# A change to a kernel

A Trainium2 kernel in Tile for eight cores. Each change is traced through the code before it is run; then its result is given, and at the end why.

## The inputs

From the reference program:

~~~python
kernel_name = 'mk_xattn_seq_d1_seqx_r4_e1c75d'
_drawn_inputs = setup_float32
def setup_float32(seed: int=0):
    np.random.seed(seed)
    _w = jnp.asarray
    def _rec_inputs():
        import jax
        import jax.numpy as jnp
        _rk = jax.random.key(0)
        x = -0.0002928 + 1 * jax.random.normal(jax.random.fold_in(_rk, 1), (128, 128, 256), jnp.float32)
        _lenS = 128 - jax.random.randint(jax.random.fold_in(_rk, 7), (128,), 0, max(1, 128 // 4) + 1, jnp.int32)
        _lenS2 = 128 - jax.random.randint(jax.random.fold_in(_rk, 8), (128,), 0, max(1, 128 // 4) + 1, jnp.int32)
        _ctx_1024P = jax.random.normal(jax.random.fold_in(_rk, 11), (128, 16, 256), jnp.float32)
        _ctx_1024c = jax.random.dirichlet(jax.random.fold_in(_rk, 511), 0.3 * jnp.ones((16,), jnp.float32), (128, 128))
        _ctx_1024t = jnp.einsum('bsk,bkd->bsd', _ctx_1024c, _ctx_1024P)
        _ctx_1024t = _ctx_1024t * jax.lax.rsqrt(jnp.mean(jnp.square(_ctx_1024t)) + 1e-12) * 0.953939
        ctx_1024 = -1.39393e-06 + 0.999914 * (_ctx_1024t + 0.3 * jax.random.normal(jax.random.fold_in(_rk, 611), (128, 128, 256), jnp.float32))
        return (x, ctx_1024)
    x, ctx_1024 = _rec_inputs()
    def _L0_xattn_setup():
        import jax, jax.numpy as jnp
        import numpy as np
        B, S, H, N_HEAD = (2, 512, 256, 16)
        NEG = float(-2 ** 32 + 1)
        EPS = 1e-08
        key = jax.random.key(0)
        ks = jax.random.split(key, 11)
        sc = 0.02
        return {'queries': jax.random.normal(ks[0], (B, S, H), dtype=jnp.float32), 'keys': jax.random.normal(ks[1], (B, S, H), dtype=jnp.float32), 'values': jax.random.normal(ks[2], (B, S, H), dtype=jnp.float32), 'Wq': jax.random.normal(ks[3], (H, H), dtype=jnp.float32) * sc, 'bq': jax.random.normal(ks[4], (H,), dtype=jnp.float32) * sc, 'Wk': jax.random.normal(ks[5], (H, H), dtype=jnp.float32) * sc, 'bk': jax.random.normal(ks[6], (H,), dtype=jnp.float32) * sc, 'Wv': jax.random.normal(ks[7], (H, H), dtype=jnp.float32) * sc, 'bv': jax.random.normal(ks[8], (H,), dtype=jnp.float32) * sc, 'Wo': jax.random.normal(ks[9], (H, H), dtype=jnp.float32) * sc, 'bo': jax.random.normal(ks[10], (H,), dtype=jnp.float32) * sc}
    _L0_xattn_all = _L0_xattn_setup()
    _L0_xattn_in = {k: v for k, v in _L0_xattn_all.items() if k in ('Wq', 'bq', 'Wk', 'bk', 'Wv', 'bv', 'Wo', 'bo')}
    del _L0_xattn_all
    return {'x': x, 'ctx_1024': ctx_1024, 'L0_xattn_Wq': _L0_xattn_in['Wq'], 'L0_xattn_bq': _L0_xattn_in['bq'], 'L0_xattn_Wk': _L0_xattn_in['Wk'], 'L0_xattn_bk': _L0_xattn_in['bk'], 'L0_xattn_Wv': _L0_xattn_in['Wv'], 'L0_xattn_bv': _L0_xattn_in['bv'], 'L0_xattn_Wo': _L0_xattn_in['Wo'], 'L0_xattn_bo': _L0_xattn_in['bo']}
def setup_float32(seed=0):
    import zlib
    import numpy as np
    out = dict(_drawn_inputs(seed))
    spreads = {}
    factors = {'ctx_1024': 3.093,
     'L0_xattn_Wq': 8.0,
     'L0_xattn_bq': 8.0,
     'L0_xattn_Wk': 8.0,
     'L0_xattn_bk': 49.5,
     'L0_xattn_Wv': 3.049,
     'L0_xattn_bv': 21.733,
     'L0_xattn_bo': 4.191}
    for name, (base, spread) in spreads.items():
        noise = np.random.default_rng([zlib.crc32(name.encode()), seed]).standard_normal(out[name].shape)
        drawn = base * np.exp(spread * noise) if base else spread * noise
        out[name] = jnp.asarray(drawn.astype(out[name].dtype))
    for name, factor in factors.items():
        out[name] = (out[name] * factor).astype(out[name].dtype)
    return out
def setup_inputs():
    return {k: jnp.asarray(v).astype(jnp.bfloat16) for k, v in setup_float32(0).items()}
~~~

## The kernel

This version passes the check below.

~~~python
import contextlib
from concourse import bass, mybir
from concourse.libnrt import (
    PhysicalAddress,
    get_dma_mask_from_physical,
    logical_to_physical_core_id,
)
from concourse.masks import make_identity
F32 = mybir.dt.float32
BF16 = mybir.dt.bfloat16
U32 = mybir.dt.uint32
ACT = mybir.ActivationFunctionType
ALU = mybir.AluOpType
NB = 16
NF = NB * 256 + 2
C0 = 76.0
NEG = -2.0 ** 32
RLO, RHI = 1e-35, 1e34
KS = 2.0 ** -103
PIECES = [(2 * i, 2 * i + 2) for i in range(4)] + [(i, i + 1) for i in range(8, 16)]
def input_shard_spec():
    return {}
def kernel(tc, ins, outs):
    nc = tc.nc
    x, ctx = ins["x"], ins["ctx_1024"]
    out = outs[0]
    with contextlib.ExitStack() as es, contextlib.ExitStack() as fast:
        cst = es.enter_context(tc.sbuf_pool(name="cst", bufs=1))
        big = es.enter_context(tc.sbuf_pool(name="big", bufs=1))
        wk = es.enter_context(tc.sbuf_pool(name="wk", bufs=2))
        wp = es.enter_context(tc.sbuf_pool(name="wp", bufs=8))
        pS = fast.enter_context(tc.psum_pool(name="pS", bufs=2))
        pR = fast.enter_context(tc.psum_pool(name="pR", bufs=2))
        pO = fast.enter_context(tc.psum_pool(name="pO", bufs=2))
        xs = big.tile([128, NB, 256], BF16, name="xs")
        cs = big.tile([128, NB, 256], BF16, name="cs")
        res = big.tile([128, NF], BF16, name="res")
        gat = big.tile([128, 7, NF], BF16, name="gat")
        nc.gpsimd.memset(gat[:, :, NB * 256:NF], 0.0)
        W = {n: cst.tile([128, 2, 256], BF16, name="w" + n) for n in ("Wk", "Wq", "Wv", "Wo")}
        def loadw(eng, n):
            eng.dma_start(out=W[n][:], in_=ins["L0_xattn_" + n].rearrange("(c p) f -> p c f", p=128))
        bcol = cst.tile([128, 3, 2], BF16, name="bcol")
        def loadb(eng, i, n):
            eng.dma_start(out=bcol[:, i, :], in_=ins["L0_xattn_" + n].rearrange("(c p) -> p c", p=128), allow_slow_non_contiguous=True)
        def loadx(rank, b0, b1):
            src = slice(rank * NB + b0, rank * NB + b1)
            nc.sync.dma_start(out=cs[:, b0:b1, :], in_=ctx[src].rearrange("b p f -> p b f"))
            nc.sync.dma_start(out=xs[:, b0:b1, :], in_=x[src].rearrange("b p f -> p b f"))
        bor = cst.tile([1, 256], BF16, name="bor")
        nbv = cst.tile([128, 256], BF16, name="nbv")
        for arm in tc.SwitchCoreId([mybir.EngineType.SP, mybir.EngineType.Activation], n=256):
            rank = arm.logical % 8
            loadw(nc.scalar, "Wk")
            loadx(rank, 0, 2)
            loadw(nc.scalar, "Wq")
            loadb(nc.sync, 1, "bk")
            loadb(nc.sync, 0, "bq")
            loadw(nc.scalar, "Wo")
            loadb(nc.scalar, 2, "bv")
            nc.scalar.dma_start(out=bor[:], in_=ins["L0_xattn_bo"][None, :])
            loadx(rank, 2, 4)
            loadw(nc.sync, "Wv")
            nc.sync.dma_start(out=nbv[:], in_=ins["L0_xattn_bv"][None, :].broadcast_to([128, 256]))
            for b0 in (4, 8, 12):
                loadx(rank, b0, b0 + 4)
        wo = W["Wo"]
        mbias = cst.tile([128, 1], F32, name="mbias")
        nc.vector.memset(mbias[:], -C0)
        nc.scalar.preload_act_table_set("natural_log_exp_and_others")
        zero = cst.tile([128, 512], BF16, name="zero")
        nc.vector.memset(zero[:].bitcast(U32), 0)
        ident = cst.tile([128, 128], BF16, name="ident")
        make_identity(nc, ident[:])
        par = cst.tile([128, 2], F32, name="par")
        hm = cst.tile([128, 8, 16], F32, name="hm")
        nc.gpsimd.memset(hm[:], 0.0)
        nc.gpsimd.affine_select(hm[:], hm[:], pattern=[[16, 8], [1, 16]], compare_op=ALU.not_equal, fill=1.0, base=0, channel_multiplier=-1)
        nc.vector.tensor_reduce(par[:], hm[:].rearrange("p (m s) i -> p s m i", s=2), axis=mybir.AxisListType.XY, op=ALU.add)
        Vx = []
        for i in range(3):
            v = cst.tile([128, 2, 16, 17], BF16, name=f"vx{i}")
            nc.gpsimd.memset(v[:, :, :, 16:17], 1.0)
            Vx.append(v)
        half = cst.tile([128, 4], F32, name="half")
        nc.gpsimd.memset(half[:], 0.5)
        one = cst.tile([128, 1], BF16, name="one")
        nc.gpsimd.memset(one[:], KS)
        fl = cst.tile([128, 4], F32, name="fl")
        bad = cst.tile([1, 1], mybir.dt.int32, name="bad")
        e1 = cst.tile([128, 1], BF16, name="e1")
        nc.gpsimd.memset(e1[:], 1.0)
        tri = cst.tile([128, 4, 128], BF16, name="tri")
        nc.gpsimd.memset(tri[:], 0.0)
        nc.gpsimd.affine_select(tri[:], tri[:], pattern=[[0, 4], [1, 128]], compare_op=ALU.is_ge, fill=NEG, base=0, channel_multiplier=-1)
        bqf = cst.tile([128, 2], F32, name="bqf")
        bkf = cst.tile([128, 2], F32, name="bkf")
        Rall = cst.tile([128, 16, 17], F32, name="Rall")
        bY = cst.tile([128, 256], BF16, name="bY")
        e2 = cst.tile([128, 128], BF16, name="e2")
        nc.gpsimd.memset(bY[:], 0.0)
        nc.gpsimd.memset(e2[:], 0.0)
        nc.gpsimd.memset(e2[0:1], 1.0)
        nc.gpsimd.memset(e2[32:33], 1.0)
        bf = cst.tile([1, 256], F32, name="bf")
        bh = cst.tile([1, 256], F32, name="bh")
        def biasprep():
            pb = pR.tile([128, 512], F32, name="rot")
            for c in range(2):
                nc.tensor.matmul(pb[0:1, 0:256], lhsT=bcol[:, 2, c:c + 1], rhs=wo[:, c, :], start=c == 0, stop=c == 1)
            nc.vector.tensor_tensor(bf[:], pb[0:1, 0:256], bor[:], op=ALU.add)
            nc.vector.tensor_copy(bY[0:1, :], bf[:])
        def biaslow():
            nc.vector.tensor_tensor(bh[:], bf[:], bY[0:1, :], op=ALU.subtract)
            nc.vector.tensor_copy(bY[32:33, :], bh[:])
        T, KT, QT, Qz, P, S, ps, On, OT, po, rrs, mvs, sds, st6s = ({} for _ in range(14))
        def warm_pe(n):
            for i in range(n):
                w = pO.tile([128, 512], F32, name="po")
                nc.tensor.matmul(w[:, 0:256], lhsT=zero[:, 0:128], rhs=zero[:, 0:256], start=True, stop=True)
        def warm_rot(n):
            w = pR.tile([128, 2, 256], F32, name="rot")
            for i in range(n):
                nc.tensor.matmul(w[:, i % 2, :], lhsT=zero[:, 0:128], rhs=zero[:, 0:256], start=True, stop=True)
        def t_first(i, s):
            pt = pR.tile([128, 2, 2, 256], BF16, name="rot")
            for b in range(2):
                for c in range(2):
                    nc.tensor.transpose(pt[:, i, c, b * 128:(b + 1) * 128], s[:, b, c * 128:(c + 1) * 128], ident[:])
            nc.vector.tensor_copy(T[0][:, i].bitcast(U32), pt[:, i].bitcast(U32))
        def t_pe(p):
            ps["T", p] = pt = pR.tile([128, 2, 2, 256], BF16, name="rot")
            for i, s in enumerate((cs, xs)):
                for b in range(2):
                    for c in range(2):
                        nc.tensor.transpose(pt[:, i, c, b * 128:(b + 1) * 128], s[:, 2 * p + b, c * 128:(c + 1) * 128], ident[:])
        def t_copy(p):
            T[p] = t = wk.tile([128, 2, 2, 256], BF16, name="T", bufs=4)
            nc.vector.tensor_copy(t[:].bitcast(U32), ps.pop(("T", p))[:].bitcast(U32))
        def proj(p, i, w):
            ps[w, p] = a = pR.tile([128, 2, 256], F32, name="rot")
            for oc in range(2):
                oo = slice(oc * 128, (oc + 1) * 128)
                for ic in range(2):
                    nc.tensor.matmul(a[:, oc, :], lhsT=W[w][:, ic, oo], rhs=T[p][:, i, ic, :], start=ic == 0, stop=ic == 1)
        def k_pe(p):
            proj(p, 0, "Wk")
        def q_pe(p):
            proj(p, 1, "Wq")
        def k_dve(p, oc=0):
            if p not in KT:
                KT[p] = wk.tile([128, 2, 256], BF16, name="KT", bufs=4)
            nc.vector.tensor_scalar(KT[p][:, oc, :], ps["Wk", p][:, oc, :], bkf[:, oc:oc + 1], 0.0, op0=ALU.add, op1=ALU.max)
        def k_act(p):
            nc.scalar.activation(KT[p][:, 1, :], ps["Wk", p][:, 1, :], ACT.Relu, bias=bkf[:, 1:2])
        def q_relu(p):
            a = ps.pop(("Wq", p))
            QT[p] = wk.tile([128, 2, 256], BF16, name="QT")
            for oc in range(2):
                nc.scalar.activation(QT[p][:, oc, :], a[:, oc, :], ACT.Relu, bias=bqf[:, oc:oc + 1])
        def q_z(p):
            Qz[p] = wk.tile([128, 2, 2, 256], BF16, name="Qz", bufs=4)
            for s in range(2):
                nc.vector.tensor_scalar(Qz[p][:, s], QT[p][:], par[:, s:s + 1], None, op0=ALU.mult)
        def v_pe(p):
            ps["Wv", p] = a = pR.tile([128, 2, 256], F32, name="rot")
            for b in range(2):
                tb = slice(b * 128, (b + 1) * 128)
                for ic in range(2):
                    nc.tensor.matmul(a[:, b, :], lhsT=T[p][:, 0, ic, tb], rhs=W["Wv"][:, ic, :], start=ic == 0, stop=ic == 1)
        def v_evac(p):
            a = ps.pop(("Wv", p))
            nb = nbv[:].rearrange("p (h d) -> p h d", d=16)[:, None, :, :].to_broadcast([128, 2, 16, 16])
            nc.vector.tensor_tensor(Vx[p % 3][:, :, :, 0:16], a[:].rearrange("p b (h d) -> p b h d", d=16), nb, op=ALU.max)
        def s_pe(e, mask=False):
            B, hf = e // 2, e % 2
            p, tb = B // 2, slice((B % 2) * 128, (B % 2 + 1) * 128)
            S[e] = s_ = pS.tile([128, 2, 2, 2, 128], F32, name="st")
            if mask:
                for jj in range(2):
                    nc.tensor.matmul(s_[:, jj], lhsT=ident[:], rhs=tri[:], start=True, stop=False)
            for oc in range(2):
                for jj in range(2):
                    j = hf * 2 + jj
                    pr = slice(32 * j, 32 * j + 32)
                    nc.tensor.matmul(s_[:, jj, oc], lhsT=KT[p][pr, oc, tb], rhs=Qz[p][pr, :, oc, tb], start=not mask, stop=not mask or oc == 1)
        def exp(e, mask=True):
            P[e] = p = wp.tile([128, 2, 2, 2, 128], BF16, name="P")
            nc.scalar.activation(p[:], S.pop(e)[:], ACT.Exp, bias=mbias[:], scale=0.25)
            if not mask:
                return
            pm = p[:].rearrange("p j o s q -> p (j o s) q")
            nc.gpsimd.affine_select(pm, pm, pattern=[[0, 8], [1, 128]], compare_op=ALU.is_ge, fill=0.0, base=0, channel_multiplier=-1)
        def pv_pe(B):
            p, b = B // 2, B % 2
            po[B] = o = pO.tile([128, 512], F32, name="po") if B < 15 else pR.tile([128, 512], F32, name="rot")
            for c in range(2):
                nc.tensor.matmul(o[:, 272:273], lhsT=KT[p][:, c, b * 128:(b + 1) * 128], rhs=one[:], start=c == 0, stop=c == 1)
            for hf in range(2):
                for oc in range(2):
                    for jj in range(2):
                        for s in range(2):
                            h = oc * 8 + (hf * 2 + jj) * 2 + s
                            nc.tensor.matmul(o[:, h:h + 257:16], lhsT=P[2 * B + hf][:, jj, oc, s, :], rhs=Vx[p % 3][:, b, h, :], start=True, stop=True)
        def o_recip(B):
            nc.vector.reciprocal(Rall[:, B], po[B][:, 256:273])
        def o_norm(B):
            On[B] = wk.tile([128, 16, 16], BF16, name="On")
            nc.vector.tensor_tensor(On[B][:], po[B][:, 0:256].rearrange("p (d h) -> p h d", h=16),
                                    Rall[:, B, 0:16].rearrange("p (h o) -> p h o", o=1).to_broadcast([128, 16, 16]), op=ALU.mult)
        def o_tr(B):
            pt = po[B][:, 288:416].bitcast(BF16).rearrange("p (c q) -> p c q", c=2)
            ob = On[B][:].rearrange("p h d -> p (h d)")
            for c in range(2):
                nc.tensor.transpose(pt[:, c, :], ob[:, c * 128:(c + 1) * 128], ident[:])
        def o_copy_dve(B):
            OT[B] = wk.tile([128, 2, 128], BF16, name="OT")
            nc.vector.tensor_copy(OT[B][:].bitcast(U32).rearrange("p c q -> p (c q)"), po[B][:, 288:416].bitcast(U32))
        def o_copy(B):
            OT[B] = wk.tile([128, 2, 128], BF16, name="OT")
            nc.scalar.copy(OT[B][:], po[B][:, 288:416].bitcast(BF16).rearrange("p (c q) -> p c q", c=2))
        def y_pe(B):
            nc.tensor.matmul(po[B][:, 0:256], lhsT=e2[:], rhs=bY[:], start=True, stop=False)
            for c in range(2):
                nc.tensor.matmul(po[B][:, 0:256], lhsT=OT[B][:, c, :], rhs=wo[:, c, :], start=False, stop=c == 1)
        def resid(B):
            rrs[B] = wk.tile([128, 256], BF16, name="rr", bufs=6)
            nc.vector.scalar_tensor_tensor(rrs[B][:], po.pop(B)[:, 0:256], 0.0, xs[:, B, :], op0=ALU.max, op1=ALU.add)
        def stats(B):
            if B % 2 == 0:
                mvs[B // 2] = wk.tile([128, 2, 2], F32, name="mv", bufs=4)
            st6s[B] = wk.tile([128, 6], F32, name="st6")
            nc.vector.bn_stats(st6s[B][:], rrs[B][:])
        def aggr(B):
            nc.vector.bn_aggr(mvs[B // 2][:, B % 2, :], st6s[B][:])
        def pow_(p, b0=0, b1=2):
            if b0 == 0:
                sds[p] = wk.tile([128, 2], F32, name="sd")
            nc.gpsimd.tensor_tensor(sds[p][:, b0:b1], mvs[p][:, b0:b1, 1], half[:, b0:b1], op=ALU.pow)
        def sd_eps(p, b0=0, b1=2):
            sd = sds[p]
            nc.vector.tensor_scalar(sd[:, b0:b1], sd[:, b0:b1], (256.0 / 255.0) ** 0.5, 1e-8, op0=ALU.mult, op1=ALU.add)
        def sd_inv(p, b0=0, b1=2):
            nc.vector.reciprocal(sds[p][:, b0:b1], sds[p][:, b0:b1])
        def sd_act(B):
            p, b = B // 2, B % 2
            if b == 0:
                sds[p] = wk.tile([128, 2], F32, name="sd")
            sd = sds[p][:, b:b + 1]
            nc.scalar.activation(sd, mvs[p][:, b, 1:2], ACT.Ln, scale=256.0 / 255.0)
            nc.scalar.activation(sd, sd, ACT.Exp, scale=0.5)
        def sd_act_eps(B):
            sd = sds[B // 2][:, B % 2:B % 2 + 1]
            nc.vector.tensor_scalar(sd, sd, 1e-8, None, op0=ALU.add)
        def sd_act_inv(B):
            sd_inv(B // 2, B % 2, B % 2 + 1)
        def norm1(B):
            norm(B // 2, B % 2, B % 2 + 1)
        def norm(p, b0=0, b1=2):
            for b in range(b0, b1):
                nc.vector.tensor_scalar(res[:, (2 * p + b) * 256:(2 * p + b + 1) * 256], rrs[2 * p + b][:], mvs[p][:, b, 0:1], sds[p][:, b:b + 1], op0=ALU.subtract, op1=ALU.mult)
        def norm_act(B):
            p, b = B // 2, B % 2
            nb = wk.tile([128, 1], F32, name="nb")
            nc.vector.tensor_scalar(nb[:], mvs[p][:, b, 0:1], sds[p][:, b:b + 1], -1.0, op0=ALU.mult, op1=ALU.mult)
            nc.scalar.activation(res[:, B * 256:(B + 1) * 256], rrs[B][:], ACT.Identity, bias=nb[:], scale=sds[p][:, b:b + 1])
        def piece(end):
            for pi, (b0, b1) in enumerate(PIECES):
                if b1 == end:
                    send(tc, cc, pi, b0, b1, gat, res, out)
        def do(f, i, n, *more):
            if 0 <= i < n:
                f(i, *more)
        ENG = mybir.EngineType
        with (tc.collective(replica_groups=[list(range(8))], shared_outs=[gat[:]], sems=len(PIECES)) as cc,
              tc.manual_schedule(engines={ENG.PE, ENG.Activation, ENG.DVE, ENG.Pool})):
            last = 7
            T[0] = wk.tile([128, 2, 2, 256], BF16, name="T", bufs=4)
            warm_pe(8)
            t_first(0, cs)
            warm_pe(2)
            t_first(1, xs)
            warm_pe(1)
            nc.vector.tensor_copy(bkf[:], bcol[:, 1, :])
            nc.vector.tensor_copy(bqf[:], bcol[:, 0, :])
            k_pe(0)
            q_pe(0)
            q_relu(0)
            k_dve(0)
            k_dve(0, 1)
            q_z(0)
            biasprep()
            t_pe(1)
            s_pe(0)
            exp(0)
            s_pe(1)
            t_copy(1)
            biaslow()
            nc.vector.tensor_scalar(nbv[:], nbv[:], -1.0, None, op0=ALU.mult)
            k_pe(1)
            q_pe(1)
            exp(1)
            k_dve(1)
            k_dve(1, 1)
            q_relu(1)
            v_pe(0)
            q_z(1)
            v_evac(0)
            t_pe(2)
            for B in range(13):
                m = B // 2
                odd = B % 2
                e = 2 * B + 2
                do(o_recip, B - 1, 16)
                do(aggr, B - 3, 16)
                if not odd and m >= 2:
                    pow_(m - 2)
                do(o_norm, B - 1, 16)
                if odd and m >= 2:
                    norm(m - 2, 1, 2)
                    piece(2 * m - 2)
                do(o_copy, B - 2, 13)
                if odd:
                    do(k_act, m + 2, 8)
                if not odd and B:
                    do(q_relu, m + 1, 8)
                s_pe(e)
                exp(e)
                s_pe(e + 1)
                exp(e + 1)
                do(y_pe, B - 2, 16)
                if B == 0:
                    t_copy(2)
                    k_pe(2)
                    k_dve(2)
                    pv_pe(0)
                    t_pe(3)
                elif odd:
                    do(t_copy, m + 3, 8)
                    do(v_pe, m + 1, 8)
                    do(o_tr, B - 1, 16)
                    do(resid, B - 2, 16)
                    do(q_pe, m + 2, 8)
                    if m == 6:
                        warm_rot(4)
                    pv_pe(B)
                    do(stats, B - 2, 16)
                    do(v_evac, m + 1, 8)
                else:
                    do(k_pe, m + 2, 8)
                    if m == 6:
                        warm_rot(4)
                    do(resid, B - 2, 16)
                    do(o_tr, B - 1, 16)
                    do(q_z, m + 1, 8)
                    do(t_pe, m + 3, 8)
                    if m >= 5:
                        warm_rot(4)
                    if m >= 2:
                        sd_eps(m - 2)
                    pv_pe(B)
                    do(stats, B - 2, 16)
                    if m >= 2:
                        sd_inv(m - 2)
                    do(k_dve, m + 2, 8)
                    if m >= 2:
                        norm(m - 2, 0, 1)
                    if m == 6:
                        piece(9)
            o_recip(12)
            aggr(10)
            o_norm(12)
            norm(4, 1, 2)
            piece(10)
            o_copy(11)
            s_pe(28)
            exp(28)
            s_pe(29)
            sd_act(10)
            exp(29)
            y_pe(11)
            v_pe(7)
            o_tr(12)
            resid(11)
            s_pe(30)
            exp(30)
            pv_pe(13)
            stats(11)
            o_copy_dve(12)
            sd_act_eps(10)
            v_evac(7)
            o_recip(13)
            sd_act_inv(10)
            aggr(11)
            sd_act(11)
            o_norm(13)
            y_pe(12)
            s_pe(31, True)
            exp(31, False)
            resid(12)
            norm1(10)
            piece(11)
            o_tr(13)
            pv_pe(14)
            stats(12)
            o_copy_dve(13)
            aggr(12)
            sd_act(12)
            y_pe(13)
            o_recip(14)
            sd_act_eps(11)
            o_norm(14)
            o_tr(14)
            o_copy(14)
            resid(13)
            sd_act_inv(11)
            sd_act_eps(12)
            norm1(11)
            piece(12)
            pv_pe(15)
            o_recip(15)
            sd_act_inv(12)
            y_pe(14)
            o_norm(15)
            norm_act(12)
            piece(13)
            warm_rot(2)
            o_tr(15)
            resid(14)
            o_copy(15)
            stats(13)
            stats(14)
            aggr(13)
            sd_act(13)
            aggr(14)
            sd_act(14)
            y_pe(15)
            resid(15)
            sd_act_eps(13)
            stats(15)
            sd_act_inv(13)
            sd_act_eps(14)
            aggr(15)
            sd_act(15)
            sd_act_inv(14)
            norm1(13)
            piece(14)
            norm1(14)
            piece(15)
            sd_act_eps(15)
            nc.vector.tensor_reduce(fl[:, 0:1], Rall[:], axis=mybir.AxisListType.XY, op=ALU.min)
            sd_act_inv(15)
            nc.vector.tensor_reduce(fl[:, 1:2], Rall[:], axis=mybir.AxisListType.XY, op=ALU.max)
            norm1(15)
            nc.vector.tensor_scalar(fl[:, 0:1], fl[:, 0:1], RLO, None, op0=ALU.is_ge)
            nc.vector.scalar_tensor_tensor(fl[:, 2:3], fl[:, 1:2], RHI, fl[:, 0:1], op0=ALU.is_le, op1=ALU.mult)
            nc.vector.tensor_scalar(res[:, NB * 256:NF], fl[:, 2:3].to_broadcast([128, 2]), -1.0, 1.0, op0=ALU.mult, op1=ALU.add)
            piece(16)
            pf = pR.tile([128, 2, 256], F32, name="rot")
            nc.tensor.matmul(pf[0:1, 0, 0:1], lhsT=e1[:], rhs=res[:, NB * 256:NB * 256 + 1], start=True, stop=True)
            nc.tensor.matmul(pf[0:1, 0, 1:8], lhsT=e1[:], rhs=gat[:, :, NB * 256], start=True, stop=True)
            nc.vector.tensor_reduce(fl[0:1, 3:4], pf[0:1, 0, 0:8], axis=mybir.AxisListType.X, op=ALU.add)
            nc.vector.tensor_copy(bad[:], fl[0:1, 3:4])
        fast.close()
        with tc.If(nc.values_load(bad[:], min_val=0, max_val=1024) != 0):
            exact(tc, ins, out, W, ident, hm, bcol, nbv, bor)
def send(tc, cc, pi, b0, b1, gat, res, out):
    nc = tc.nc
    total = 3 * 16 + 4 * 8
    ov = out.rearrange("(r b) p f -> r p b f", b=NB)
    sl = slice(b0 * 256, NF if b1 == NB else b1 * 256)
    for arm in tc.SwitchCoreId([mybir.EngineType.Pool, mybir.EngineType.SP], n=256):
        rank = arm.logical % 8
        if rank == 0:
            nc.sync.dma_start(out=ov[0][:, b0:b1, :], in_=res[:, b0 * 256:b1 * 256].rearrange("p (b f) -> p b f", f=256))
            if pi == 0:
                cc.wait_entry_barrier(synchronizes=[gat[:, :, sl]])
            cc.wait_inc(cc.sems[pi], total, acquire=[gat[:, :, sl]])
            for b in range(b0, b1):
                nc.sync.dma_start(out=ov[1:8, :, b, :].rearrange("r p f -> p r f"), in_=gat[:, :, b * 256:b * 256 + 256])
        else:
            node = arm.node_id_4
            dst = logical_to_physical_core_id(arm.logical - rank, node & 1, trn_type="TRN2")
            src = int(arm) % 128
            pa = PhysicalAddress.from_phys(dst)
            cc.remote_dma(gat[:, rank - 1, sl], res[:, sl], remote_sem=cc.sems[pi],
                          pid=pa.pnc, routing_id=pa.rid, dma_engine_mask=get_dma_mask_from_physical(src, dst))
def exact(tc, ins, out, W, ident, hm, bcol, nbv, bor):
    nc = tc.nc
    with (tc.sbuf_pool(name="fs", bufs=1) as fs, tc.psum_pool(name="fp", bufs=1) as fp):
        def sb(shape, dt, name):
            return fs.tile(shape, dt, name="f_" + name)
        def psum(shape, dt, name):
            return fp.tile(shape, dt, name="f_" + name)
        h8 = sb([128, 8], F32, "h8")
        nc.vector.tensor_reduce(h8[:], hm[:], axis=mybir.AxisListType.X, op=ALU.add)
        bf = sb([128, 2, 2], F32, "bf")
        nc.vector.tensor_copy(bf[:], bcol[:, 0:2, :])
        one = sb([128, 128], BF16, "one")
        nc.vector.memset(one[:], 1.0)
        half = sb([128, 1], F32, "half")
        nc.vector.memset(half[:], 0.5)
        with tc.For_i(0, 128, 1) as i:
            cx = sb([128, 2, 256], BF16, "cx")
            nc.sync.dma_start(out=cx[:, 0, :], in_=ins["ctx_1024"][bass.ds(i, 1)].rearrange("b p f -> p (b f)"))
            nc.sync.dma_start(out=cx[:, 1, :], in_=ins["x"][bass.ds(i, 1)].rearrange("b p f -> p (b f)"))
            pt = psum([128, 2, 2, 128], BF16, "pt")
            for a in range(2):
                for c in range(2):
                    nc.tensor.transpose(pt[:, a, c, :], cx[:, a, c * 128:(c + 1) * 128], ident[:])
            T = sb([128, 2, 2, 128], BF16, "T")
            nc.vector.tensor_copy(T[:], pt[:])
            KQ = sb([128, 2, 2, 128], BF16, "KQ")
            pq = psum([128, 2, 2, 128], F32, "pq")
            for a, w in enumerate(("Wk", "Wq")):
                for oc in range(2):
                    for ic in range(2):
                        nc.tensor.matmul(pq[:, a, oc, :], lhsT=W[w][:, ic, oc * 128:(oc + 1) * 128], rhs=T[:, a, ic, :], start=ic == 0, stop=ic == 1)
            for a in range(2):
                for oc in range(2):
                    nc.vector.tensor_scalar(KQ[:, a, oc, :], pq[:, a, oc, :], bf[:, 1 - a, oc:oc + 1], 0.0, op0=ALU.add, op1=ALU.max)
            pv = psum([128, 256], F32, "pv")
            for ic in range(2):
                nc.tensor.matmul(pv[:], lhsT=T[:, 0, ic, :], rhs=W["Wv"][:, ic, :], start=ic == 0, stop=ic == 1)
            vf = sb([128, 256], F32, "vf")
            V = sb([128, 256], BF16, "V")
            nc.vector.tensor_tensor(vf[:], pv[:], nbv[:], op=ALU.subtract)
            nc.vector.tensor_scalar(V[:], vf[:], 0.0, None, op0=ALU.max)
            pk = psum([128, 128], F32, "pk")
            for c in range(2):
                nc.tensor.matmul(pk[:], lhsT=one[:], rhs=KQ[:, 0, c, :], start=c == 0, stop=c == 1)
            keep = sb([128, 128], F32, "keep")
            drop = sb([128, 128], F32, "drop")
            nc.vector.tensor_scalar(keep[:], pk[:], 0.0, None, op0=ALU.not_equal)
            nc.vector.tensor_scalar(drop[:], keep[:], -1.0, -NEG, op0=ALU.add, op1=ALU.mult)
            On = sb([128, 256], BF16, "On")
            for h in range(16):
                oc, m = h // 8, h % 8
                Qm = sb([128, 128], BF16, "Qm")
                nc.vector.tensor_scalar(Qm[:], KQ[:, 1, oc, :], h8[:, m:m + 1], None, op0=ALU.mult)
                psc = psum([128, 128], F32, "psc")
                nc.tensor.matmul(psc[:], lhsT=Qm[:], rhs=KQ[:, 0, oc, :], start=True, stop=True)
                t = sb([128, 128], F32, "t")
                nc.vector.scalar_tensor_tensor(t[:], psc[:], 0.25, keep[:], op0=ALU.mult, op1=ALU.mult)
                nc.vector.tensor_tensor(t[:], t[:], drop[:], op=ALU.add)
                nc.gpsimd.affine_select(t[:], t[:], pattern=[[-1, 128]], compare_op=ALU.is_ge, fill=NEG, base=0, channel_multiplier=1)
                mx = sb([128, 2], F32, "mx")
                nc.vector.tensor_reduce(mx[:, 0:1], t[:], axis=mybir.AxisListType.X, op=ALU.max)
                nc.vector.tensor_scalar(t[:], t[:], mx[:, 0:1], None, op0=ALU.subtract)
                p = sb([128, 128], BF16, "p")
                nc.scalar.activation(p[:], t[:], ACT.Exp)
                ppt = psum([128, 128], BF16, "ppt")
                nc.tensor.transpose(ppt[:], p[:], ident[:])
                pT = sb([128, 128], BF16, "pT")
                nc.vector.tensor_copy(pT[:], ppt[:])
                nc.vector.tensor_reduce(mx[:, 0:1], p[:], axis=mybir.AxisListType.X, op=ALU.add)
                nc.vector.reciprocal(mx[:, 1:2], mx[:, 0:1])
                po = psum([128, 16], F32, "po")
                nc.tensor.matmul(po[:], lhsT=pT[:], rhs=V[:, h * 16:h * 16 + 16], start=True, stop=True)
                nc.vector.tensor_scalar(On[:, h * 16:h * 16 + 16], po[:], mx[:, 1:2], None, op0=ALU.mult)
            pot = psum([128, 2, 128], BF16, "pt")
            for c in range(2):
                nc.tensor.transpose(pot[:, c, :], On[:, c * 128:(c + 1) * 128], ident[:])
            OT = sb([128, 2, 128], BF16, "OT")
            nc.vector.tensor_copy(OT[:], pot[:])
            py = psum([128, 256], F32, "pv")
            nc.tensor.matmul(py[:], lhsT=one[0:1, :], rhs=bor[:, 0:256], start=True, stop=False)
            for c in range(2):
                nc.tensor.matmul(py[:], lhsT=OT[:, c, :], rhs=W["Wo"][:, c, :], start=False, stop=c == 1)
            rr = sb([128, 256], F32, "rr")
            nc.vector.scalar_tensor_tensor(rr[:], py[:], 0.0, cx[:, 1, :], op0=ALU.max, op1=ALU.add)
            st6 = sb([128, 6], F32, "st6")
            mv = sb([128, 2], F32, "mv")
            nc.vector.bn_stats(st6[:], rr[:])
            nc.vector.bn_aggr(mv[:], st6[:])
            sd = sb([128, 1], F32, "sd")
            nc.gpsimd.tensor_tensor(sd[:], mv[:, 1:2], half[:], op=ALU.pow)
            nc.vector.tensor_scalar(sd[:], sd[:], (256.0 / 255.0) ** 0.5, 1e-8, op0=ALU.mult, op1=ALU.add)
            nc.vector.reciprocal(sd[:], sd[:])
            y = sb([128, 256], BF16, "y")
            nc.vector.tensor_scalar(y[:], rr[:], mv[:, 0:1], sd[:], op0=ALU.subtract, op1=ALU.mult)
            nc.sync.dma_start(out=out[bass.ds(i, 1)].rearrange("b p f -> p (b f)"), in_=y[:])
~~~

## The check

Each version is built for the chip and then run in the instruction-level simulator with its race detector on. The run must end, and the outputs must be finite and agree with the reference within bounds. A version can fail by a data race, a semaphore race, a deadlock, NaN or inf, wrong values, a read of memory that it has not written, or a refusal by the build. The simulator fills memory that was never written with NaN and refuses most reads of bytes that still belong to an earlier tile. Tile gives a tile its slot at its first write; tiles of one tag take their slots in the order in which the code first writes them, while other ready work may be reordered; a deadlock over slots is found when the kernel is built. The race detector takes semaphore waits and drains, with what follows from them, as order. Queue order serves between TensorE's matmuls and transposes, except in the row-tile case below; on another engine it does not order a compute instruction's write after an earlier compute instruction's read, whatever the distance. It also counts as data races, when nothing orders them, two engines on one PSUM bank and 32-partition quadrant, reads included; two matmuls from different row tiles of one tiling mode into one bank and quadrant; and two Pool instructions in which different Q7 cores both read or both write the same 16 partitions, the cores being counted from each operand's start partition. A wait on an engine's compute instruction covers its earlier compute instructions. Most reads of SBUF or PSUM bytes last written under another tensor's name are refused, padding included.

## Change 1, to the kernel above

~~~diff
--- before.py
+++ after.py
@@ -12,7 +12,7 @@
 ACT = mybir.ActivationFunctionType
 ALU = mybir.AluOpType
 NB = 16
-NF = NB * 256 + 2
+NF = NB * 256 + NB
 C0 = 76.0
 NEG = -2.0 ** 32
 RLO, RHI = 1e-35, 1e34
@@ -37,6 +37,7 @@
         res = big.tile([128, NF], BF16, name="res")
         gat = big.tile([128, 7, NF], BF16, name="gat")
         nc.gpsimd.memset(gat[:, :, NB * 256:NF], 0.0)
+        nc.gpsimd.memset(res[:, NB * 256:NF], 0.0)
         W = {n: cst.tile([128, 2, 256], BF16, name="w" + n) for n in ("Wk", "Wq", "Wv", "Wo")}
         def loadw(eng, n):
             eng.dma_start(out=W[n][:], in_=ins["L0_xattn_" + n].rearrange("(c p) f -> p c f", p=128))
@@ -67,6 +68,8 @@
         wo = W["Wo"]
         mbias = cst.tile([128, 1], F32, name="mbias")
         nc.vector.memset(mbias[:], -C0)
+        eps = cst.tile([128, 1], F32, name="eps")
+        nc.vector.memset(eps[:], 1e-8)
         nc.scalar.preload_act_table_set("natural_log_exp_and_others")
         zero = cst.tile([128, 512], BF16, name="zero")
         nc.vector.memset(zero[:].bitcast(U32), 0)
@@ -86,7 +89,10 @@
         nc.gpsimd.memset(half[:], 0.5)
         one = cst.tile([128, 1], BF16, name="one")
         nc.gpsimd.memset(one[:], KS)
-        fl = cst.tile([128, 4], F32, name="fl")
+        fl = cst.tile([128, 16, 17], F32, name="fl")
+        out_of = cst.tile([128, 16, 17], BF16, name="out_of")
+        todo = cst.tile([1, 128], F32, name="todo")
+        nbad = cst.tile([1, 1], F32, name="nbad")
         bad = cst.tile([1, 1], mybir.dt.int32, name="bad")
         e1 = cst.tile([128, 1], BF16, name="e1")
         nc.gpsimd.memset(e1[:], 1.0)
@@ -249,6 +255,10 @@
             sd = sds[p][:, b:b + 1]
             nc.scalar.activation(sd, mvs[p][:, b, 1:2], ACT.Ln, scale=256.0 / 255.0)
             nc.scalar.activation(sd, sd, ACT.Exp, scale=0.5)
+        def inv_act(B):
+            sd = sds[B // 2][:, B % 2:B % 2 + 1]
+            nc.scalar.activation(sd, sd, ACT.Ln, bias=eps[:])
+            nc.scalar.activation(sd, sd, ACT.Exp, scale=-1.0)
         def sd_act_eps(B):
             sd = sds[B // 2][:, B % 2:B % 2 + 1]
             nc.vector.tensor_scalar(sd, sd, 1e-8, None, op0=ALU.add)
@@ -389,8 +399,10 @@
             o_copy_dve(12)
             sd_act_eps(10)
             v_evac(7)
+            sd_act_inv(10)
             o_recip(13)
-            sd_act_inv(10)
+            norm1(10)
+            piece(11)
             aggr(11)
             sd_act(11)
             o_norm(13)
@@ -398,72 +410,67 @@
             s_pe(31, True)
             exp(31, False)
             resid(12)
-            norm1(10)
-            piece(11)
             o_tr(13)
+            sd_act_eps(11)
             pv_pe(14)
             stats(12)
             o_copy_dve(13)
+            sd_act_inv(11)
             aggr(12)
             sd_act(12)
             y_pe(13)
             o_recip(14)
-            sd_act_eps(11)
+            norm1(11)
+            piece(12)
             o_norm(14)
+            pv_pe(15)
             o_tr(14)
             o_copy(14)
+            inv_act(12)
             resid(13)
-            sd_act_inv(11)
-            sd_act_eps(12)
-            norm1(11)
-            piece(12)
-            pv_pe(15)
             o_recip(15)
-            sd_act_inv(12)
+            stats(13)
             y_pe(14)
             o_norm(15)
-            norm_act(12)
+            norm1(12)
             piece(13)
+            aggr(13)
+            sd_act(13)
+            nc.gpsimd.tensor_scalar(fl[:], Rall[:], RLO, RHI, op0=ALU.max, op1=ALU.min)
+            nc.gpsimd.tensor_tensor(out_of[:], fl[:], Rall[:], op=ALU.not_equal)
             warm_rot(2)
             o_tr(15)
+            o_copy(15)
+            inv_act(13)
             resid(14)
-            o_copy(15)
-            stats(13)
             stats(14)
-            aggr(13)
-            sd_act(13)
+            norm1(13)
+            piece(14)
             aggr(14)
             sd_act(14)
+            inv_act(14)
             y_pe(15)
+            pf = pR.tile([128, 512], F32, name="rot")
+            for h in range(17):
+                nc.tensor.matmul(pf[0:1, 0:16], lhsT=e1[:], rhs=out_of[:, :, h], start=h == 0, stop=h == 16)
+            nc.scalar.copy(res[0:1, NB * 256:NF], pf[0:1, 0:16])
             resid(15)
-            sd_act_eps(13)
             stats(15)
-            sd_act_inv(13)
-            sd_act_eps(14)
+            norm1(14)
+            piece(15)
             aggr(15)
             sd_act(15)
-            sd_act_inv(14)
-            norm1(13)
-            piece(14)
-            norm1(14)
-            piece(15)
-            sd_act_eps(15)
-            nc.vector.tensor_reduce(fl[:, 0:1], Rall[:], axis=mybir.AxisListType.XY, op=ALU.min)
-            sd_act_inv(15)
-            nc.vector.tensor_reduce(fl[:, 1:2], Rall[:], axis=mybir.AxisListType.XY, op=ALU.max)
+            inv_act(15)
             norm1(15)
-            nc.vector.tensor_scalar(fl[:, 0:1], fl[:, 0:1], RLO, None, op0=ALU.is_ge)
-            nc.vector.scalar_tensor_tensor(fl[:, 2:3], fl[:, 1:2], RHI, fl[:, 0:1], op0=ALU.is_le, op1=ALU.mult)
-            nc.vector.tensor_scalar(res[:, NB * 256:NF], fl[:, 2:3].to_broadcast([128, 2]), -1.0, 1.0, op0=ALU.mult, op1=ALU.add)
             piece(16)
-            pf = pR.tile([128, 2, 256], F32, name="rot")
-            nc.tensor.matmul(pf[0:1, 0, 0:1], lhsT=e1[:], rhs=res[:, NB * 256:NB * 256 + 1], start=True, stop=True)
-            nc.tensor.matmul(pf[0:1, 0, 1:8], lhsT=e1[:], rhs=gat[:, :, NB * 256], start=True, stop=True)
-            nc.vector.tensor_reduce(fl[0:1, 3:4], pf[0:1, 0, 0:8], axis=mybir.AxisListType.X, op=ALU.add)
-            nc.vector.tensor_copy(bad[:], fl[0:1, 3:4])
+            nc.vector.tensor_scalar(todo[:, 0:NB], res[0:1, NB * 256:NF], 0.0, None, op0=ALU.not_equal)
+            nc.vector.tensor_scalar(todo[:, NB:128].rearrange("p (r b) -> p r b", b=NB), gat[0:1, :, NB * 256:NF], 0.0, None, op0=ALU.not_equal)
+            nc.vector.tensor_reduce(nbad[:], todo[:], axis=mybir.AxisListType.X, op=ALU.add)
+            nc.vector.tensor_copy(bad[:], nbad[:])
         fast.close()
-        with tc.If(nc.values_load(bad[:], min_val=0, max_val=1024) != 0):
-            exact(tc, ins, out, W, ident, hm, bcol, nbv, bor)
+        n = nc.values_load(bad[:], min_val=0, max_val=128)
+        with tc.If(n != 0):
+            exact(tc, ins, out, W, ident, hm, bcol, nbv, bor, todo, n)
 def send(tc, cc, pi, b0, b1, gat, res, out):
     nc = tc.nc
     total = 3 * 16 + 4 * 8
@@ -485,7 +492,7 @@
             pa = PhysicalAddress.from_phys(dst)
             cc.remote_dma(gat[:, rank - 1, sl], res[:, sl], remote_sem=cc.sems[pi],
                           pid=pa.pnc, routing_id=pa.rid, dma_engine_mask=get_dma_mask_from_physical(src, dst))
-def exact(tc, ins, out, W, ident, hm, bcol, nbv, bor):
+def exact(tc, ins, out, W, ident, hm, bcol, nbv, bor, todo, n):
     nc = tc.nc
     with (tc.sbuf_pool(name="fs", bufs=1) as fs, tc.psum_pool(name="fp", bufs=1) as fp):
         def sb(shape, dt, name):
@@ -500,7 +507,18 @@
         nc.vector.memset(one[:], 1.0)
         half = sb([128, 1], F32, "half")
         nc.vector.memset(half[:], 0.5)
-        with tc.For_i(0, 128, 1) as i:
+        num = sb([1, 128], F32, "num")
+        nc.gpsimd.iota(num[:], pattern=[[1, 128]], base=1, channel_multiplier=0, allow_small_or_imprecise_dtypes=True)
+        with tc.For_i(0, n, 1):
+            pick = sb([1, 128], F32, "pick")
+            top = sb([1, 1], F32, "top")
+            idx = sb([1, 1], mybir.dt.int32, "idx")
+            nc.vector.tensor_tensor(pick[:], todo[:], num[:], op=ALU.mult)
+            nc.vector.tensor_reduce(top[:], pick[:], axis=mybir.AxisListType.X, op=ALU.max)
+            nc.vector.tensor_scalar(idx[:], top[:], -1.0, None, op0=ALU.add)
+            nc.vector.tensor_scalar(pick[:], num[:], top[:, 0:1], None, op0=ALU.not_equal)
+            nc.vector.tensor_tensor(todo[:], todo[:], pick[:], op=ALU.mult)
+            i = nc.values_load(idx[:], min_val=0, max_val=127)
             cx = sb([128, 2, 256], BF16, "cx")
             nc.sync.dma_start(out=cx[:, 0, :], in_=ins["ctx_1024"][bass.ds(i, 1)].rearrange("b p f -> p (b f)"))
             nc.sync.dma_start(out=cx[:, 1, :], in_=ins["x"][bass.ds(i, 1)].rearrange("b p f -> p (b f)"))
~~~

### Trace

1. The hunks in order:
   - `NF` goes from 4098 to 4112, so `res`, `gat` and the last `sl` grow.
   - A Pool memset of `res[:, 4096:4112]` is added.
   - `eps` [128,1] is added.
   - `fl` becomes [128,16,17] F32. `out_of`, `todo` and `nbad` are new.
   - `inv_act` is new: two ACT instructions on one `sd` column.
   - The tail moves `sd_act_inv`, `norm1`, `piece` and `pv_pe(15)`. It uses `inv_act` for blocks 12 to 15 and `norm1(12)` in place of `norm_act(12)`.
   - The flag now comes from two Pool instructions, 17 matmuls into `pf` (tag `rot`) and an ACT copy into `res`.
   - `todo`, `nbad` and `bad` are formed on VectorE, and `n` is loaded.
   - `exact` loops `n` times and picks its index from `todo`.

2. Shapes of the wider rows. The last piece has `b0, b1 = 15, 16`, so `sl` is 3840:4112, which is 272 columns. `gat[:, rank - 1, sl]` and `res[:, sl]` match at [128,272]. `total` is 48 + 32 = 80 per piece and counts completion increments, not bytes. The number of sends and their masks are unchanged, so the count stands.

3. Is the tail of `res` written before the send? Rows 1 to 127 come only from the new memset, and row 0 from `nc.scalar.copy(res[0:1, NB * 256:NF], pf[0:1, 0:16])`. Both precede `piece(16)` in code and write the same tile, so Tile orders memset, copy and DMA. Earlier pieces end at column 3840 at most and do not touch the tail.

4. Chains for each block in the tail:
   - Block 10: `sd_act`, `sd_act_eps`, `sd_act_inv`, `norm1`, `piece(11)`.
   - Block 11: `aggr`, `sd_act`, `sd_act_eps`, `sd_act_inv`, `norm1(11)`, `piece(12)`.
   - Blocks 12 to 15: `sd_act`, `inv_act`, `norm1`. The VectorE `sd_act_eps` and `sd_act_inv` calls are gone for all four, so epsilon is added once, by `bias=eps[:]`.

   `inv_act` computes exp(-ln(sd + 1e-8)), the wanted reciprocal. `eps` is memset under its own name before the loop. The Trainium skill's ScalarE page allows a per-partition bias pointer and puts Ln and Exp together in `natural_log_exp_and_others`. An exp error of a few hundred ULP is far below a bf16 step. The in-place read after write on ACT is a tile dependency that Tile guards.

5. Slots of the small tags:
   - `sd` (2): `sds[6]` at `sd_act(12)` needs `sds[4]` free, last read by `norm(4, 1, 2)` just after the loop. `sds[7]` at `sd_act(14)` needs `sds[5]`, last read by `norm1(11)`, earlier.
   - `st6` (2): `stats(13)` needs `aggr(11)`, `stats(14)` needs `aggr(12)` and `stats(15)` needs `aggr(13)`. All are earlier.
   - `OT` (2): `o_copy(15)` needs `y_pe(13)`, earlier.
   - `On` (2): `o_norm(15)` needs `o_tr(13)`, earlier.
   - `po` (2): `pv_pe(14)` needs `resid(12)`, earlier.

6. Slots of `rot` (2). Trip B=12 makes two warm tiles, X then Y. `v_pe(7)` takes X, `pv_pe(15)` takes Y, `warm_rot(2)` takes X after `v_evac(7)`, and `pf` takes X again, since the warm tile has no reader. Y belongs to `po[15]`, whose last reader `resid(15)` stands after the `pf` matmuls and after the ACT copy in the code. Can this lock?

7. The queues by hand:
   - PE ends with `y_pe(14)`, `warm_rot(2)`, `o_tr(15)`, `y_pe(15)`, `pf`. Nothing needed by `resid(15)` stands behind `pf`.
   - VectorE runs `resid(14)`, `stats(14)`, `norm1(13)`, `aggr(14)`, `resid(15)`. It needs `inv_act(13)` and `y_pe(15)`.
   - ACT runs `o_copy(15)`, `inv_act(13)`, `sd_act(14)`, `inv_act(14)`, the copy of `pf`, `sd_act(15)`. Everything VectorE needs up to `resid(15)` stands before the copy, and `sd_act(14)` needs only `aggr(14)`.

   So `resid(15)` can run without waiting for `pf`, and `pf` runs in X, then the copy, then `sd_act(15)`. No cycle arises with order held per engine. Tag order is also kept, since no later `rot` tile exists.

8. Does moving `pv_pe(15)` ahead of `o_tr(14)` create a cycle? It needs `P[30]` and `P[31]` from `exp(30)` and `exp(31)`, and `Vx[1]` from `v_evac(7)`. All are issued earlier on ACT and VectorE, and none waits for `o_tr(14)`. `norm1(12)` waits for `inv_act(12)`, which is behind `o_copy(14)`, hence `o_tr(14)`, hence `o_norm(14)`, which is earlier on VectorE. This closes without a loop.

9. The Pool pair: `fl[:]` is Rall clamped to [1e-35, 1e34], and `out_of` marks where they differ. All operands are SBUF, so the GpSimd ban on PSUM is met. `Rall` is complete, since `o_recip(15)` stands earlier. The GpSimd page of the Trainium skill warns that consecutive Pool instructions do not synchronise cores. Here both start at partition 0, each core rereads its own partitions, and Tile tracks `fl` as well. `piece(13)` stands ahead on Pool and waits for `norm1(12)`, which does not depend on `out_of`, so `out_of` is reached.

10. `pf`: the left operand is [128,1], the right `out_of[:, :, h]` is [128,16], and the output is [1,16]. One group has `start=h == 0` and `stop=h == 16`, and every column read is written. Counts reach at most 2176. Rounding to bf16 cannot turn a nonzero count into zero, so the test on `res` stays exact. The ACT read follows PE through the tile dependency, and no other tile shares the bank.

11. `todo[:, 0:16]` reads `res` row 0. `todo[:, 16:128]` as [1,7,16] reads `gat[0:1, :, 4096:4112]`, also [1,7,16]. On rank 0, `cc.wait_inc(..., acquire=[gat[:, :, sl]])` of piece 16 covers those bytes. Elsewhere they hold the memset zeros, whose range follows `NF`. Index 16 + (rank-1)*16 + b is rank*16 + b, the batch number in `out`. All 128 entries are written before the reduce, and the sum is F32.

12. `exact`: trip one takes the largest flagged `num` (1 to 128) and subtracts 1 for `idx`. It clears that entry through `pick` = (num != top), and `n` trips empty the list. `idx` lies in 0..127, matching the bounds. `num` is written by iota before the loop; `pick`, `top` and `idx` before their reads. `n` serves both the If and the dynamic loop end. Whether the fixed inputs reach this path cannot be settled from the lines; the range limits are the old ones.

13. Space: `fl`, `out_of` and `todo` add about 2 KiB, and `gat` and `res` 224 bytes. The named tiles stay far below the limit.

14. No certain fault was found. The riskiest access is the write of `pf` under the tag `rot` while `po[15]` still holds the other slot, ahead of `resid(15)` in the code. The y_pe(15)-to-`resid(15)` chain does not wait for `pf`, since every ACT instruction it needs stands before the copy. Next is the register-bounded loop in `exact`. The forecast is a pass, with a build-time slot deadlock as the likeliest alternative.

Verdict before the run: it passes the check (chance of passing: 75 in 100).

### Result

The version was refused by the build.

~~~text
AssertionError: tensor_tensor on nc.gpsimd: not_equal with in0 dt.float32, in1 dt.float32 and out dt.bfloat16 has no Pool-engine datapath: with a floating-point out the Pool engine runs only pow, or add, subtract and mult on floating-point inputs (neuron-cc: NCC_IBIR766 "the Pool engine only supports pow/add/subtract/mult for float TensorTensor", or NCC_IXCG966 / NCC_IXCG083 when in0 is a 32- or 64-bit integer); use nc.vector.tensor_tensor
~~~

## Trying a fix

The message refuses a `tensor_tensor` on `nc.gpsimd` with `not_equal`, both inputs float32 and the output bfloat16. With a floating-point output the Pool engine runs only pow, add, subtract and mult. The only such call is the new `nc.gpsimd.tensor_tensor(out_of[:], fl[:], Rall[:], op=ALU.not_equal)`: `fl` and `Rall` are F32, `out_of` is BF16. Step 9 checked memory, cores and order, but not the operation. The clamp one line above was accepted, and the other Pool `tensor_tensor` calls use pow. A repair that keeps this two-tensor comparison needs an engine that runs it and keeps the 0/1 marks that the `pf` matmuls count. VectorE does both, and `exact` already uses `not_equal` there. Subtracting on Pool would keep the engine, but its signed differences would not be the 0/1 marks that the `pf` matmuls count.

~~~diff
--- before.py
+++ after.py
@@ -438,5 +438,5 @@
             sd_act(13)
             nc.gpsimd.tensor_scalar(fl[:], Rall[:], RLO, RHI, op0=ALU.max, op1=ALU.min)
-            nc.gpsimd.tensor_tensor(out_of[:], fl[:], Rall[:], op=ALU.not_equal)
+            nc.vector.tensor_tensor(out_of[:], fl[:], Rall[:], op=ALU.not_equal)
             warm_rot(2)
             o_tr(15)
~~~

VectorE accepts the comparison, so this refusal goes. VectorE now waits there for the Pool clamp, which needs `o_recip(15)` and stands behind `piece(13)`, hence `norm1(12)`; both are earlier on VectorE, so no cycle closes. Both inputs start at partition 0, and space is unchanged. The remaining risk is what the refusal hid: the slot of `pf`, and in `exact` the register-bounded loop and the index loaded inside it. A pass is more likely than not. Chance of passing: 74 in 100.

The patched version passed the check.

The pass confirms that the build accepts the comparison on VectorE and that the slot of `pf` and the dynamic loop build. It does not show that `exact` ran; the patched version was not run on a chip. The patch cures the fault and keeps the change's flag. It gives up the comparison on Pool: VectorE now takes it and waits for the Pool clamp before `resid(14)`. The printed code shows no second place to mend.

## Why change 1 failed

The deciding rule comes from the message alone: what the Pool engine may run on two tensors depends on the operation together with the output dtype. Before the change every two-tensor Pool instruction, in `pow_` and in `exact`, used `ALU.pow`, so the kernel stayed inside that rule. The clamp by constants is a `tensor_scalar`, which the refusal does not concern, and it could stay on Pool.

On a chip. The build refuses this version, so no program exists and nothing reaches a chip.

The trace in hindsight. Step 9 went wrong. It says "All operands are SBUF, so the GpSimd ban on PSUM is met", then turns to core order and to the wait on `piece(13)`. It took for granted that the operation exists on that engine.

The printed code gave a reason to ask: the passing kernel's comparisons on Pool are all `affine_select` tests. That does not prove the refusal; the rule itself had to be known.

Step 14 ranked the `pf` slot as the riskiest access and a slot deadlock as the likeliest alternative. The patched version keeps `pf` under the tag `rot`, with its matmuls and the ACT copy still before `resid(15)` in the code, and it builds and passes.

Step 8 has a smaller slip that changes nothing: `P[30]` does not come from ACT alone, since `exp(30)` also runs an `affine_select` on Pool, which stands earlier in the code as well.

The counts hold on a recount: up to 2176 terms for each block, and 224 added bytes per partition for `res` and `gat`. `fl`, `out_of` and `todo` take 2144 bytes, which is 2128 more than before because the old `fl` took 16, so "about 2 KiB" stands.

To carry over. When a change puts a new two-tensor operation on Pool, check the operation together with its input and output dtypes, not only the memory and the order: with a floating-point output the message allows only pow, or add, subtract and mult on floating-point inputs.
